# A change to a kernel

A Trainium2 kernel in raw Bass. Each change is traced through the code before it is run; then its result is given, and at the end why.

## The inputs

From the reference program:

~~~python
kernel_name = 'mk_conv_preact_d2_conv_nchw64_2e1203'
~~~

The reference program's inputs, by name, type and shape:

~~~text
x: float32 [8, 64, 256, 256]
L0_conv_weights1: float32 [64, 64, 32, 32]
L0_conv_weights2: float32 [64, 64, 32, 32]
L1_conv_Wq: float32 [64, 64]
L1_conv_bq: float32 [64]
L1_conv_Wk: float32 [64, 64]
L1_conv_bk: float32 [64]
L1_conv_Wv: float32 [64, 64]
L1_conv_bv: float32 [64]
L1_conv_Wo: float32 [8, 64]
L1_conv_bo: float32 [8]
~~~

## The kernel

This version passes the check below.

~~~python
from contextlib import ExitStack
import concourse.bass as bass
import numpy as np
from concourse import mybir
F32 = mybir.dt.float32
I32 = mybir.dt.int32
U32 = mybir.dt.uint32
ALU = mybir.AluOpType
ACT = mybir.ActivationFunctionType
AX = mybir.AxisListType
P = 128
B, C, H, W = 8, 64, 256, 256
MODES = 32
KH = 2 * MODES
R = 4
GP = 512
J = GP // P
GROUPS = H * W // GP
GROUP_BITS = GROUPS.bit_length() - 1
NG = J * R
SEG = GROUPS // 4
TURN = 8
RX = 8
RR = 4
RP = 4
EPS = 1e-5
KV = 2 * C
QO = C + 2 * R
C_DR = 0
C_DC = C_DR + 2 * KH
C_DH = C_DC + 2 * MODES
C_DW = C_DH + 2 * P
C_ID = C_DW + W
C_GX = C_ID + P
C_GY = C_GX + NG
C_GM = C_GY + GROUPS + 1
C_END = C_GM + P
def shape_constants():
    t = np.zeros((P, C_END), np.float64)
    kh = np.concatenate([np.arange(MODES), np.arange(H - MODES, H)])
    kw = np.arange(MODES)
    p = np.arange(P)
    def weight(k, n):
        return np.where((k == 0) | (k == n - 1), 1.0, 2.0)
    def cosine(a, b, n):
        return np.cos(np.pi * ((a * b) % (2 * (n - 1))) / (n - 1))
    for j in range(2):
        h = 2 * p + j
        t[:, C_DR + j * KH:C_DR + (j + 1) * KH] = weight(h, H)[:, None] * cosine(h[:, None], kh[None, :], H)
        t[0:KH, C_DH + j * P:C_DH + (j + 1) * P] = weight(kh, H)[:, None] * cosine(kh[:, None], h[None, :], H)
        w = P * j + p
        t[:, C_DC + j * MODES:C_DC + (j + 1) * MODES] = weight(w, W)[:, None] * cosine(w[:, None], kw[None, :], W)
    t[0:MODES, C_DW:C_DW + W] = weight(kw, W)[:, None] * cosine(kw[:, None], np.arange(W)[None, :], W)
    t[KH:2 * KH, C_DH:C_DW] = t[0:KH, C_DH:C_DW]
    t[MODES:2 * MODES, C_DW:C_ID] = t[0:MODES, C_DW:C_ID]
    t[:, C_ID:C_ID + P] = np.eye(P)
    px = J * p[:, None] + np.arange(J)[None, :]
    t[:, C_GX:C_GX + NG] = np.repeat(px % W, R, axis=1)
    s = np.arange(GROUPS + 1) % GROUPS
    t[:, C_GY:C_GY + GROUPS + 1] = (GP // W) * s[None, :] + (J * p // W)[:, None]
    c = np.arange(C)
    same = (c[:, None] // 2 == c[None, :] // 2) / (2.0 * H * W)
    t[0:C, C_GM:C_GM + P] = np.concatenate([same, same], axis=1)
    return t.astype(np.float32)
def batches(eng, body):
    body(0, 0)
    with eng.Fori(0, (B - 2) // 2) as i:
        body(2 * i + 1, 1)
        body(2 * i + 2, 0)
    body(B - 1, 1)
def slots(eng, body, first=False, last=False, count=SEG):
    turns = count // TURN
    lo, hi = (1 if first else 0), (turns - 1 if last else turns)
    if first:
        for u in range(TURN):
            body(u, u)
    with eng.Fori(lo, hi) as t:
        for u in range(TURN):
            body(TURN * t + u, u)
    if last:
        for u in range(TURN):
            body(TURN * (turns - 1) + u, u)
def uses(s, u, ring):
    return (s - u) // TURN * (TURN // ring) + u // ring + 1
def is_end(s):
    return isinstance(s, int) and s == SEG
def reached(s, lag):
    return not isinstance(s, int) or s >= lag
def value(eng, v):
    return v if isinstance(v, int) else eng.to_reg(v)
def at_least(eng, sem, value):
    if isinstance(value, int) and value <= 0:
        return
    eng.wait_ge(sem, value)
def spectral_conv_and_sampled_attention(nc, x, w1, w2, Wq, bq, Wk, bk, Wv, bv, Wo, bo, consts, out):
    ctx = ExitStack()
    with ctx:
        def sb(name, shape, dt=F32):
            return ctx.enter_context(nc.sbuf_tensor(name, shape, dt))
        def sem(name):
            return ctx.enter_context(nc.semaphore(name))
        def sems(name, n):
            return [sem(f"{name}{i}") for i in range(n)]
        x1 = nc.dram_tensor("x1", (B * GROUPS, C, GP), F32, kind="Internal").ap()
        tab = [nc.dram_tensor(f"kv_rows{i}", (H * W, KV), F32, kind="Internal").ap() for i in range(2)]
        x_planes = x.rearrange("b c (p j) w -> (b c) p (j w)", j=2)
        out_v = out.rearrange("b c (s g) w -> b c s (g w)", s=GROUPS)
        w_modes = [w.rearrange("i o x y -> i o (x y)") for w in (w1, w2)]
        tab_v = [t.rearrange("(g p j) c -> g p (j c)", p=P, j=J) for t in tab]
        cst = sb("cst", [P, C_END])
        Dr = cst[:, C_DR:C_DC].rearrange("p (j k) -> p j k", j=2)
        Dc = cst[:, C_DC:C_DH].rearrange("p (v k) -> p v k", v=2)
        Dh = cst[:, C_DH:C_DW].rearrange("k (j p) -> k j p", j=2)
        Dw = cst[0:2 * MODES, C_DW:C_ID]
        ident = cst[:, C_ID:C_GX]
        gridx = cst[:, C_GX:C_GY]
        gridy = cst[:, C_GY:C_GM]
        gmean = cst[0:C, C_GM:C_END]
        ones = sb("ones", [P, P])
        wb = sb("wb", [C + 1, 3, C + 1])
        wob = sb("wob", [2 * R, C + 1])
        woT = sb("woT", [C + 1, 2 * R])
        waug = sb("waug", [C + 1, KV + QO])
        norm = sb("norm", [C + 1, C + 1])
        wkv = sb("wkv", [C + 1, KV])
        wqo = sb("wqo", [C + 1, 2, QO])
        xg = sb("xg", [C + 1, RX, GP])
        qs = sb("qs", [P, RR, J * C])
        idx = sb("idx", [P, RR, NG], U32)
        pos = sb("pos", [P, 2, NG])
        posi = sb("posi", [P, 2, NG], I32)
        posr = sb("posr", [P, 2, NG])
        above = sb("above", [P, 2, NG])
        rows = sb("rows", [P, RR, NG, KV])
        prod = sb("prod", [P, NG, C])
        pv = prod
        score = sb("score", [P, NG])
        attn = sb("attn", [P, NG])
        xa = sb("xa", [P, RP, 2, GP])
        T1 = sb("T1", [P, 2, KH, C])
        T1s = sb("T1s", [P, 2, 2, C])
        wm = sb("wm", [P, 2, C, 2 * MODES])
        xds = sb("xds", [P, 2, MODES, 2])
        ofs = sb("ofs", [C, 2, MODES])
        V = sb("V", [MODES, C, 2, MODES])
        Vs = sb("Vs", [2 * MODES, 2, KH])
        x1o = sb("x1o", [P, 2, 2, GP])
        xd = sb("xd", [C + 1, 2, 4, GP])
        kvs = sb("kvs", [P, 2, 4, J * KV])
        Us = kvs[:, 0, 0:2, 0:W]
        bn = sb("bn", [P, C, 6])
        bnv = bn[:, :, :].rearrange("p c (e k) -> p c e k", e=2)
        msq = sb("msq", [P, C, 2])
        msqs = sb("msqs", [P, C])
        st = sb("st", [P, 2 * C])
        cs = sb("cs", [C, 2])
        gs = sb("gs", [P, 2])
        mm = sb("mm", [P, 1])
        var = sb("var", [P, 1])
        vare = sb("vare", [P, 1])
        std = sb("std", [P, 1])
        rstd = sb("rstd", [P, 1])
        meanc = norm[0:C, 0:C]
        def bank(name):
            return ctx.enter_context(nc.psum_tensor(name, [P, 512], F32))
        ps_qo = [bank("ps_qo0"), bank("ps_qo1")]
        ps_y = bank("ps_y")
        ps_m = bank("ps_m")
        ps_b = [bank(f"ps_b{i}") for i in range(4)]
        PM_SUM, PM_GS, PM_MB, PM_W = 0, 4, 64, 128
        consts_loaded = sem("consts_loaded")
        weights_loaded = sem("weights_loaded")
        memsets_done = sem("memsets_done")
        w_transposed = sem("w_transposed")
        w_copied = sem("w_copied")
        xg_loaded = sems("xg_loaded", RX)
        qo_ready = sem("qo_ready")
        q_copied = sem("q_copied")
        pos_step = sem("pos_step")
        idx_ready = sem("idx_ready")
        gathered = [sems(f"gathered{u}_", 2) for u in range(RR)]
        prod_done = sem("prod_done")
        score_ready = sem("score_ready")
        attn_ready = sem("attn_ready")
        pv_ready = sem("pv_ready")
        y_ready = sem("y_ready")
        out_ready = sem("out_ready")
        out_stored = sems("out_stored", RX)
        xa_loaded = sems("xa_loaded", RP)
        rowdct_done = sem("rowdct_done")
        xa_used = sem("xa_used")
        t1_written = sem("t1_written")
        t1_adjusted = sem("t1_adjusted")
        bn_done = sem("bn_done")
        wm_loaded = sems("wm_loaded", 2)
        t1_staged = sem("t1_staged")
        coldct_done = sem("coldct_done")
        xds_ready = sem("xds_ready")
        mixed = sem("mixed")
        ofs_ready = sem("ofs_ready")
        of_transposed = sem("of_transposed")
        v_written = sem("v_written")
        v_staged = sem("v_staged")
        u_ready = sem("u_ready")
        us_ready = sem("us_ready")
        plane_ready = sem("plane_ready")
        x1_written = sem("x1_written")
        x1_stored = sems("x1_stored", 2)
        xd_loaded = sems("xd_loaded", 2)
        kv_ready = sem("kv_ready")
        kv_copied = sem("kv_copied")
        kv_stored = sems("kv_stored", 2)
        mean_raw = sem("mean_raw")
        stat_step = sem("stat_step")
        sums_ready = sem("sums_ready")
        std_ready = sem("std_ready")
        mean_spread = sem("mean_spread")
        norm_ready = sem("norm_ready")
        wn_ready = sem("wn_ready")
        wkvqo_ready = sem("wkvqo_ready")
        STAT_STEPS = 11
        def lead(eng):
            eng.wait_ge(consts_loaded, 16)
        block = ctx.enter_context(nc.Block())
        @block.sync
        def _(sp):
            sp.dma_start(cst[:, :], consts).then_inc(consts_loaded, 16)
            for i, (w, b) in enumerate(((Wk, bk), (Wv, bv), (Wq, bq))):
                sp.dma_start(wb[0:C, i, 0:C], w).then_inc(weights_loaded, 16)
                sp.dma_start(wb[0:C, i, C:C + 1], b.rearrange("(n o) -> n o", o=1)).then_inc(weights_loaded, 16)
            sp.dma_start(wob[:, 0:C], Wo).then_inc(weights_loaded, 16)
            sp.dma_start(wob[:, C:C + 1], bo.rearrange("(n o) -> n o", o=1)).then_inc(weights_loaded, 16)
            def load_planes(n, s, u, again):
                k = 2 * SEG * n + SEG * again + s
                used, read = value(sp, k - RP + 1), value(sp, SEG * n + (SEG if again else s - RP + 1))
                lead(sp)
                at_least(sp, xa_used, used)
                at_least(sp, rowdct_done, read)
                sp.dma_start(xa[:, u % RP, :, :], x_planes[bass.ds(C * n + 2 * s, 2), :, :].rearrange("i p f -> p i f")
                             ).then_inc(xa_loaded[u % RP], 16)
            def load_mixing(n, s, u):
                if u % 2 == 0:
                    at_least(sp, mixed, SEG * n + s - 2)
                    for half in range(2):
                        sp.dma_start(wm[C * half:C * (half + 1), u // 2 % 2, :, :],
                                     w_modes[half][:, :, bass.ds(MODES * s, 2 * MODES)]).then_inc(wm_loaded[u // 2 % 2], 16)
            def load_groups(n, s, u):
                at_least(sp, kv_ready, GROUPS * n + 4 * s - 4)
                sp.dma_start(xd[0:C, u % 2, :, :], x1[bass.ds(GROUPS * n + 4 * s, 4), :, :].rearrange("g c f -> c g f")
                             ).then_inc(xd_loaded[u % 2], 16)
            def x1_complete(n):
                for k in range(2):
                    sp.wait_ge(x1_stored[k], 16 * (SEG // 2) * (n + 1))
            def load_x1(G, u):
                at_least(sp, out_stored[u], 16 * (uses(G, u, RX) - 1))
                sp.dma_start(xg[0:C, u, :], x1[bass.ds(G, 1), :, :].rearrange("g c f -> c (g f)")
                             ).then_inc(xg_loaded[u], 16)
            def store_out(G, u):
                ready = value(sp, G + 1)
                lead(sp)
                sp.wait_ge(out_ready, ready)
                b, s = G >> GROUP_BITS, G & (GROUPS - 1)
                if not isinstance(G, int):
                    b = b.with_bounds(max_val=B - 1)
                sp.dma_start(out_v[bass.ds(b, 1), :, bass.ds(s, 1), :].rearrange("b c s f -> c (b s f)"),
                             xg[0:C, u, :]).then_inc(out_stored[u], 16)
            def store_and_load(G, u, load=True):
                if not isinstance(G, int) or G >= 4:
                    store_out(G - 4, (u - 4) % TURN)
                if load:
                    load_x1(G + 2, (u + 2) % TURN)
            slots(sp, lambda s, u: load_planes(0, s, u, 0), first=True)
            slots(sp, lambda s, u: load_mixing(0, s, u), first=True)
            slots(sp, lambda s, u: load_planes(0, s, u, 1), first=True)
            x1_complete(0)
            load_x1(0, 0)
            load_x1(1, 1)
            slots(sp, lambda s, u: load_groups(0, s, u), first=True)
            def batch(b, par):
                n = b + 1
                G0 = GROUPS * b
                if isinstance(b, int) and b == B - 1:
                    def slot(s, u):
                        store_and_load(G0 + s, u, load=not (isinstance(s, int) and s >= GROUPS - 2))
                    slots(sp, slot, last=True, count=GROUPS)
                    return
                def slot_a(s, u):
                    store_and_load(G0 + s, u)
                    load_planes(n, s, u, 0)
                def slot_b(s, u):
                    store_and_load(G0 + SEG + s, u)
                    load_mixing(n, s, u)
                def slot_c(s, u):
                    store_and_load(G0 + 2 * SEG + s, u)
                    load_planes(n, s, u, 1)
                def slot_d(s, u):
                    store_and_load(G0 + 3 * SEG + s, u)
                    if isinstance(s, int) and s == 0:
                        x1_complete(n)
                    load_groups(n, s, u)
                slots(sp, slot_a, first=isinstance(b, int) and b == 0)
                slots(sp, slot_b)
                slots(sp, slot_c)
                slots(sp, slot_d, first=True)
            batches(sp, batch)
            for G in range(B * GROUPS - 4, B * GROUPS):
                store_out(G, G % RX)
            for u in range(RX):
                sp.wait_ge(out_stored[u], 16 * B * GROUPS // RX)
        @block.gpsimd
        def _(pool):
            def gather(G, u, par):
                ready, used = value(pool, G + 1), value(pool, G - RR + 1)
                lead(pool)
                pool.wait_ge(idx_ready, ready)
                at_least(pool, pv_ready, used)
                for k in range(NG):
                    nc.gpsimd.indirect_dma_start(
                        out=rows[:, u % RR, k, :], out_offset=None, in_=tab[par],
                        in_offset=bass.IndirectOffsetOnAxis(ap=idx[:, u % RR, k:k + 1], axis=0),
                    ).then_inc(gathered[u % RR][k * 2 // NG], 16)
            def batch(b, par):
                stored = value(pool, 16 * (SEG // 2) * (b + 1))
                lead(pool)
                for k in range(2):
                    pool.wait_ge(kv_stored[k], stored)
                slots(pool, lambda s, u: gather(GROUPS * b + s, u, par),
                      first=isinstance(b, int) and b == 0, count=GROUPS)
            batches(pool, batch)
        @block.tensor
        def _(pe):
            mm_ = nc.tensor.matmul
            pe.wait_ge(consts_loaded, 16)
            def rowdct(n, s, u):
                k = SEG * n + s
                at_least(pe, t1_written, k - 1)
                at_least(pe, kv_copied, GROUPS * n)
                pe.wait_ge(xa_loaded[u % RP], 16 * (2 * SEG // RP * n + uses(s, u, RP)))
                T = ps_b[u % 2][:, 0:4 * KH].rearrange("w (v i k) -> w v i k", v=2, i=2)
                for v in range(2):
                    for i in range(2):
                        for j in range(2):
                            a = j * W + v * P
                            last = mm_(T[:, v, i, :], xa[:, u % RP, i, a:a + P], Dr[:, j, :], start=(j == 0), stop=(j == 1))
                last.then_inc(rowdct_done, 1)
            def coldct(n, s, u):
                k = SEG * n + s
                pe.wait_ge(t1_staged, k + 1)
                at_least(pe, xds_ready, 2 * k)
                for half in range(2):
                    for v in range(2):
                        last = mm_(ps_b[0][C * half:C * (half + 1), 0:MODES], T1s[:, v, half, :], Dc[:, v, :],
                                   start=(v == 0), stop=(v == 1))
                last.then_inc(coldct_done, 1)
            def mix(n, s, u):
                k = SEG * n + s
                scaled, loaded = value(pe, 2 * (k + 1)), value(pe, 32 * (SEG // 4 * n + uses(s, u, 4)))
                kept = value(pe, k)
                lead(pe)
                pe.wait_ge(xds_ready, scaled)
                pe.wait_ge(wm_loaded[u // 2 % 2], loaded)
                at_least(pe, ofs_ready, kept)
                for kw in range(MODES):
                    last = mm_(ps_b[1][0:C, 2 * kw:2 * kw + 2], wm[:, u // 2 % 2, :, MODES * (u % 2) + kw],
                               xds[:, u % 2, kw, :], start=True, stop=True)
                last.then_inc(mixed, 1)
            def modes_to_partitions(n, s):
                kept, left = value(pe, SEG * n + s + 1), value(pe, SEG * n + s)
                lead(pe)
                pe.wait_ge(ofs_ready, kept)
                at_least(pe, v_written, left)
                for half in range(2):
                    last = nc.tensor.transpose(ps_b[2][0:MODES, C * half:C * (half + 1)], ofs[:, half, :], ident[0:C, 0:C])
                last.then_inc(of_transposed, 1)
            def stage_b(n, s, u):
                if not is_end(s):
                    coldct(n, s, u)
                if reached(s, 2):
                    modes_to_partitions(n, s - 2)
                if reached(s, 1):
                    mix(n, s - 1, (u - 1) % TURN)
                if is_end(s):
                    modes_to_partitions(n, SEG - 1)
            def columns(n, s, u):
                k = SEG * n + s
                pe.wait_ge(v_staged, k + 1)
                at_least(pe, us_ready, k)
                mm_(ps_b[0][:, 0:W], Vs[:, :, :].rearrange("m i k -> m (i k)"), Dw, start=True, stop=True).then_inc(u_ready, 1)
            def planes(n, s, u):
                k = SEG * n + s
                pe.wait_ge(us_ready, k + 1)
                for i in range(2):
                    at_least(pe, x1_written, 2 * k - 1 + i)
                    h = slice(KH * i, KH * (i + 1))
                    for j in range(2):
                        last = mm_(ps_b[1 + i][:, W * j:W * (j + 1)], Dh[h, j, :], Us[h, u % 2, :], start=True, stop=True)
                    last.then_inc(plane_ready, 1)
            def stage_c(n, s, u):
                if not is_end(s):
                    columns(n, s, u)
                if reached(s, 1):
                    planes(n, s - 1, (u - 1) % TURN)
            def kv(n, s, u):
                pe.wait_ge(xd_loaded[u % 2], 16 * (SEG // 2 * n + uses(s, u, 2)))
                for i in range(4):
                    at_least(pe, kv_copied, GROUPS * n + 4 * s + i - 3)
                    px = xd[:, u % 2, i, :].rearrange("c (p j) -> c j p", j=J)
                    for j in range(J):
                        last = mm_(ps_b[i][:, KV * j:KV * (j + 1)], px[:, j, :], wkv[:, :], start=True, stop=True)
                    last.then_inc(kv_ready, 1)
            def statistic(f):
                pe.wait_ge(stat_step, STAT_STEPS * f + 5)
                for q in range(2):
                    last = mm_(ps_m[0:C, PM_SUM + q:PM_SUM + q + 1], st[:, C * q:C * (q + 1)], ones[:, 0:1],
                               start=True, stop=True)
                last.then_inc(sums_ready, 1)
                pe.wait_ge(stat_step, STAT_STEPS * f + 6)
                mm_(ps_m[:, PM_GS:PM_GS + 2], gmean, cs[:, :], start=True, stop=True).then_inc(sums_ready, 1)
            def spread_mean(n):
                pe.wait_ge(mean_spread, 2 * n + 1)
                mm_(ps_m[:, PM_MB:PM_MB + C], ones[0:C, :], meanc, start=True, stop=True).then_inc(mean_spread, 1)
            def normalised_weights(n):
                pe.wait_ge(norm_ready, 2 * (n + 1))
                mm_(ps_m[0:C + 1, PM_W:PM_W + KV + QO], norm[:, :], waug[:, :], start=True, stop=True).then_inc(wn_ready, 1)
            def front(G, u, par):
                at_least(pe, q_copied, G - 1)
                pe.wait_ge(xg_loaded[u], 16 * uses(G, u, RX))
                px = xg[:, u, :].rearrange("c (p j) -> c j p", j=J)
                for j in range(J):
                    last = mm_(ps_qo[u % 2][:, QO * j:QO * (j + 1)], px[:, j, :], wqo[:, par, :], start=True, stop=True)
                last.then_inc(qo_ready, 1)
            def finish(G, u):
                pe.wait_ge(pv_ready, G + 1)
                at_least(pe, out_ready, G)
                for j in range(J):
                    for r in range(R):
                        last = mm_(ps_y[0:C, P * j:P * (j + 1)], pv[:, R * j + r, :], ident,
                                   start=(r == 0), stop=(r == R - 1))
                last.then_inc(y_ready, 1)
            slots(pe, lambda s, u: rowdct(0, s, u), first=True)
            pe.wait_ge(weights_loaded, 16 * 8)
            pe.wait_ge(memsets_done, 10)
            for i in range(3):
                nc.tensor.transpose(ps_m[0:C + 1, C * i:C * (i + 1)], wb[0:C, i, :], ident[0:C, 0:C])
            nc.tensor.transpose(ps_m[0:C + 1, 3 * C:3 * C + 2 * R], wob[:, :], ident[0:2 * R, 0:2 * R]
                                ).then_inc(w_transposed, 1)
            pe.wait_ge(w_copied, 2)
            mm_(ps_m[0:C + 1, 256:256 + 2 * R], wb[:, 2, :], woT[:, :], start=True, stop=True).then_inc(w_transposed, 1)
            pe.wait_ge(w_copied, 3)
            statistic(0)
            spread_mean(0)
            slots(pe, lambda s, u: stage_b(0, s, u), first=True)
            stage_b(0, SEG, 0)
            slots(pe, lambda s, u: stage_c(0, s, u), first=True)
            stage_c(0, SEG, 0)
            statistic(1)
            normalised_weights(0)
            pe.wait_ge(wkvqo_ready, 2)
            front(0, 0, 0)
            slots(pe, lambda s, u: kv(0, s, u), first=True)
            def batch(b, par):
                n = b + 1
                G0 = GROUPS * b
                first = isinstance(b, int) and b == 0
                def main(G, u, wpar=par, has_next=True):
                    if has_next:
                        front(G + 1, (u + 1) % TURN, wpar)
                    if not isinstance(G, int) or G >= 2:
                        finish(G - 2, (u - 2) % TURN)
                if isinstance(b, int) and b == B - 1:
                    slots(pe, lambda s, u: main(G0 + s, u, has_next=not (isinstance(s, int) and s == GROUPS - 1)),
                          last=True, count=GROUPS)
                    return
                def slot_a(s, u):
                    main(G0 + s, u)
                    rowdct(n, s, u)
                def slot_b(s, u):
                    main(G0 + SEG + s, u)
                    stage_b(n, s, u)
                def slot_c(s, u):
                    main(G0 + 2 * SEG + s, u)
                    stage_c(n, s, u)
                def slot_d(s, u):
                    main(G0 + 3 * SEG + s, u, 1 - par if isinstance(s, int) and s == SEG - 1 else par)
                    kv(n, s, u)
                slots(pe, slot_a, first=first)
                statistic(2 * n)
                spread_mean(n)
                slots(pe, slot_b, first=True)
                stage_b(n, SEG, 0)
                slots(pe, slot_c, first=True)
                stage_c(n, SEG, 0)
                statistic(2 * n + 1)
                normalised_weights(n)
                ready = value(pe, 2 * (n + 1))
                lead(pe)
                pe.wait_ge(wkvqo_ready, ready)
                slots(pe, slot_d, last=True)
            batches(pe, batch)
            finish(B * GROUPS - 2, TURN - 2)
            finish(B * GROUPS - 1, TURN - 1)
        @block.vector
        def _(dve):
            v_ = nc.vector
            v_.memset(ones[:, :], 1.0).then_inc(memsets_done, 1)
            v_.memset(xg[C:C + 1, :, :], 1.0).then_inc(memsets_done, 1)
            v_.memset(xd[C:C + 1, :, :, :], 1.0).then_inc(memsets_done, 1)
            v_.memset(norm[C:C + 1, 0:C], 0.0).then_inc(memsets_done, 1)
            v_.memset(norm[C:C + 1, C:C + 1], 1.0).then_inc(memsets_done, 1)
            v_.memset(wb[C:C + 1, :, 0:C], 0.0).then_inc(memsets_done, 1)
            v_.memset(wb[C:C + 1, :, C:C + 1], 1.0).then_inc(memsets_done, 1)
            v_.memset(idx[:, :, :], 0).then_inc(memsets_done, 1)
            v_.memset(xds[:, :, :, :], 0.0).then_inc(memsets_done, 1)
            v_.memset(Vs[:, :, :], 0.0).then_inc(memsets_done, 1)
            dve.wait_ge(memsets_done, 10)
            dve.wait_ge(consts_loaded, 16)
            def plane_statistics(n, s, phase, planes):
                for i in range(2):
                    last = v_.bn_stats(bn[:, bass.ds(2 * s + i, 1), :].rearrange("p c k -> p (c k)"), planes[:, i, :])
                    last.then_inc(bn_done, 1)
                return last
            def rowdct_statistics(n, s, u):
                dve.wait_ge(xa_loaded[u % RP], 16 * (2 * SEG // RP * n + uses(s, u, RP)))
                plane_statistics(n, s, 0, xa[:, u % RP, :, :])
                dve.wait_ge(bn_done, 4 * SEG * n + 2 * s + 2)
                dve.sem_inc(xa_used, 1)
            def scale_spectrum(n, s, u):
                k = SEG * n + s
                dve.wait_ge(coldct_done, k + 1)
                at_least(dve, mixed, k - 1)
                for half in range(2):
                    h = slice(C * half, C * (half + 1))
                    v_.tensor_scalar(xds[h, u % 2, :, half], ps_b[0][h, 0:MODES], rstd[h, 0:1], None, op0=ALU.mult)\
                        .then_inc(xds_ready, 1)
            def add_planes(n, s, u):
                k = SEG * n + s
                dve.wait_ge(xa_loaded[u % RP], 16 * (2 * SEG // RP * n + SEG // RP + uses(s, u, RP)))
                at_least(dve, x1_stored[u % 2], 16 * (SEG // 2 * n + uses(s, u, 2) - 1))
                for i in range(2):
                    dve.wait_ge(plane_ready, 2 * k + 1 + i)
                    v_.tensor_tensor(x1o[:, u % 2, i, :], ps_b[1 + i][:, :], xa[:, u % RP, i, :], op=ALU.add)\
                        .then_inc(x1_written, 1)
                dve.wait_ge(x1_written, 2 * k + 2)
                dve.sem_inc(xa_used, 1)
                plane_statistics(n, s, 1, x1o[:, u % 2, :, :])
            def stage_c(n, s, u):
                if reached(s, 1):
                    add_planes(n, s - 1, (u - 1) % TURN)
            def statistic(n, phase):
                f = STAT_STEPS * (2 * n + phase)
                dve.wait_ge(bn_done, 2 * SEG * (2 * n + phase + 1))
                v_.tensor_tensor(msq[:, :, :], bnv[:, :, :, 1], bnv[:, :, :, 1], op=ALU.mult).then_inc(stat_step, 1)
                v_.tensor_tensor(st[:, 0:C], bnv[:, :, 0, 1], bnv[:, :, 1, 1], op=ALU.add).then_inc(stat_step, 1)
                v_.tensor_tensor(st[:, C:2 * C], bnv[:, :, 0, 2], bnv[:, :, 1, 2], op=ALU.add).then_inc(stat_step, 1)
                dve.wait_ge(stat_step, f + 3)
                v_.tensor_tensor(msqs[:, :], msq[:, :, 0], msq[:, :, 1], op=ALU.add).then_inc(stat_step, 1)
                dve.wait_ge(stat_step, f + 4)
                v_.scalar_tensor_tensor(out=st[:, C:2 * C], in0=msqs[:, :], scalar=float(GP // 2), in1=st[:, C:2 * C],
                                        op0=ALU.mult, op1=ALU.add).then_inc(stat_step, 1)
                dve.wait_ge(sums_ready, 2 * (2 * n + phase) + 1)
                v_.tensor_scalar(cs[:, 0:1], ps_m[0:C, PM_SUM:PM_SUM + 1], float(GP // 2), None, op0=ALU.mult)\
                    .then_inc(mean_raw, 1)
                v_.tensor_copy(cs[:, 1:2], ps_m[0:C, PM_SUM + 1:PM_SUM + 2]).then_inc(mean_raw, 1)
                dve.wait_ge(mean_raw, 2 * (2 * n + phase) + 2)
                dve.sem_inc(stat_step, 1)
                dve.wait_ge(sums_ready, 2 * (2 * n + phase) + 2)
                v_.tensor_copy(gs[:, :], ps_m[:, PM_GS:PM_GS + 2]).then_inc(stat_step, 1)
                dve.wait_ge(stat_step, f + 7)
                v_.tensor_tensor(mm[:, :], gs[:, 0:1], gs[:, 0:1], op=ALU.mult).then_inc(stat_step, 1)
                dve.wait_ge(stat_step, f + 8)
                v_.tensor_tensor(var[:, :], gs[:, 1:2], mm[:, :], op=ALU.subtract).then_inc(stat_step, 1)
                dve.wait_ge(stat_step, f + 9)
                v_.tensor_scalar(vare[:, :], var[:, :], 0.0, EPS, op0=ALU.max, op1=ALU.add).then_inc(stat_step, 1)
                dve.wait_ge(std_ready, 2 * n + phase + 1)
                v_.reciprocal(rstd[:, :], std[:, :]).then_inc(stat_step, 1)
                dve.wait_ge(stat_step, f + 11)
            def subtract_mean(n):
                v_.tensor_scalar(meanc, gmean[:, 0:C], cs[:, 0:1], None, op0=ALU.mult).then_inc(mean_spread, 1)
                dve.wait_ge(mean_spread, 2 * n + 2)
                dve.wait_ge(t1_written, SEG * (n + 1))
                for v in range(2):
                    v_.scalar_tensor_tensor(out=T1[:, v, 0, :], in0=ps_m[:, PM_MB:PM_MB + C], scalar=-2.0 * (H - 1),
                                            in1=T1[:, v, 0, :], op0=ALU.mult, op1=ALU.add).then_inc(t1_adjusted, 1)
            def normalisation(n):
                v_.tensor_scalar(norm[0:C, 0:C], ident[0:C, 0:C], rstd[0:C, 0:1], None, op0=ALU.mult)\
                    .then_inc(norm_ready, 1)
                v_.scalar_tensor_tensor(out=norm[0:C, C:C + 1], in0=gs[0:C, 0:1], scalar=-1.0, in1=rstd[0:C, :],
                                        op0=ALU.mult, op1=ALU.mult).then_inc(norm_ready, 1)
            def front(G, s, u):
                off = ps_qo[u % 2][:, 0:QO * J].rearrange("p (j q) -> p j q", j=J)[:, :, C:QO]\
                    .rearrange("p j (r a) -> p j r a", a=2)
                px = pos[:, 0, :].rearrange("p (j r) -> p j r", j=J)
                py = pos[:, 1, :].rearrange("p (j r) -> p j r", j=J)
                dve.wait_ge(qo_ready, G + 1)
                v_.tensor_tensor(px, off[:, :, :, 0], gridx.rearrange("p (j r) -> p j r", j=J), op=ALU.add)\
                    .then_inc(pos_step, 1)
                v_.tensor_scalar(py, off[:, :, :, 1], gridy[:, bass.ds(s, 1)], None, op0=ALU.add).then_inc(pos_step, 1)
                dve.wait_ge(pos_step, 7 * G + 2)
                v_.tensor_scalar(pos[:, :, :], pos[:, :, :], 0.0, float(W - 1), op0=ALU.max, op1=ALU.min)\
                    .then_inc(pos_step, 1)
                dve.wait_ge(pos_step, 7 * G + 3)
                v_.tensor_copy(posi[:, :, :], pos[:, :, :]).then_inc(pos_step, 1)
                dve.wait_ge(pos_step, 7 * G + 4)
                v_.tensor_copy(posr[:, :, :], posi[:, :, :]).then_inc(pos_step, 1)
                dve.wait_ge(pos_step, 7 * G + 5)
                v_.tensor_tensor(above[:, :, :], posr[:, :, :], pos[:, :, :], op=ALU.is_gt).then_inc(pos_step, 1)
                dve.wait_ge(pos_step, 7 * G + 6)
                v_.tensor_tensor(posr[:, :, :], posr[:, :, :], above[:, :, :], op=ALU.subtract).then_inc(pos_step, 1)
                dve.wait_ge(pos_step, 7 * G + 7)
                v_.scalar_tensor_tensor(out=idx[:, u % RR, :], in0=posr[:, 1, :], scalar=float(W), in1=posr[:, 0, :],
                                        op0=ALU.mult, op1=ALU.add).then_inc(idx_ready, 1)
            def attend(G, u):
                v = u % RR
                for k in range(2):
                    dve.wait_ge(gathered[v][k], 16 * (NG // 2) * uses(G, u, RR))
                dve.wait_ge(q_copied, G + 1)
                q = qs[:, v, :].rearrange("p (j c) -> p j c", j=J).unsqueeze(2).broadcast_to([P, J, R, C])
                v_.tensor_tensor(prod[:, :, :].rearrange("p (j r) c -> p j r c", j=J),
                                 rows[:, v, :, 0:C].rearrange("p (j r) c -> p j r c", j=J), q, op=ALU.mult)\
                    .then_inc(prod_done, 1)
                dve.wait_ge(prod_done, G + 1)
                v_.tensor_reduce(score[:, :], prod[:, :, :], axis=AX.X, op=ALU.add).then_inc(score_ready, 1)
                dve.wait_ge(attn_ready, G + 1)
                v_.tensor_tensor(pv[:, :, :], rows[:, v, :, C:KV],
                                 attn[:, :].unsqueeze(2).broadcast_to([P, NG, C]), op=ALU.mult).then_inc(pv_ready, 1)
            def finish(G, u):
                dve.wait_ge(y_ready, G + 1)
                x1_px = xg[0:C, u, :].rearrange("c (p j) -> c j p", j=J)
                v_.tensor_tensor(x1_px, ps_y[0:C, :].rearrange("c (j p) -> c j p", j=J), x1_px, op=ALU.add)\
                    .then_inc(out_ready, 1)
            slots(dve, lambda s, u: rowdct_statistics(0, s, u), first=True)
            statistic(0, 0)
            subtract_mean(0)
            slots(dve, lambda s, u: scale_spectrum(0, s, u), first=True)
            slots(dve, lambda s, u: stage_c(0, s, u), first=True)
            stage_c(0, SEG, 0)
            statistic(0, 1)
            normalisation(0)
            front(0, 0, 0)
            def batch(b, par):
                n = b + 1
                G0 = GROUPS * b
                first = isinstance(b, int) and b == 0
                def main(s, u, prepare=None, has_next=True):
                    G = G0 + s
                    if has_next:
                        front(G + 1, s + 1, (u + 1) % TURN)
                    if prepare:
                        prepare()
                    if not isinstance(G, int) or G >= 2:
                        finish(G - 2, (u - 2) % TURN)
                    if not isinstance(G, int) or G >= 1:
                        attend(G - 1, (u - 1) % TURN)
                if isinstance(b, int) and b == B - 1:
                    slots(dve, lambda s, u: main(s, u, None, not (isinstance(s, int) and s == GROUPS - 1)),
                          last=True, count=GROUPS)
                    return
                def slot_a(s, u):
                    main(s, u, lambda: rowdct_statistics(n, s, u))
                def slot_b(s, u):
                    main(SEG + s, u, lambda: scale_spectrum(n, s, u))
                def slot_c(s, u):
                    main(2 * SEG + s, u, lambda: stage_c(n, s, u))
                slots(dve, slot_a, first=first)
                statistic(n, 0)
                subtract_mean(n)
                slots(dve, slot_b)
                slots(dve, slot_c, first=True)
                stage_c(n, SEG, 0)
                statistic(n, 1)
                normalisation(n)
                slots(dve, lambda s, u: main(3 * SEG + s, u))
            batches(dve, batch)
            finish(B * GROUPS - 2, TURN - 2)
            attend(B * GROUPS - 1, TURN - 1)
            finish(B * GROUPS - 1, TURN - 1)
        @block.scalar
        def _(act):
            def copy(o, i):
                return nc.scalar.activation(o, i, ACT.Copy)
            def keep_rowdct(n, s, u):
                act.wait_ge(rowdct_done, SEG * n + s + 1)
                for i in range(2):
                    last = copy(T1[:, :, :, bass.ds(2 * s + i, 1)].rearrange("w v k c -> w v (k c)"),
                                ps_b[u % 2][:, 0:4 * KH].rearrange("w (v i k) -> w v i k", v=2, i=2)[:, :, i, :])
                last.then_inc(t1_written, 1)
            def stage_rows(n, s):
                k = SEG * n + s
                at_least(act, coldct_done, k)
                for half in range(2):
                    last = copy(T1s[:, :, half, :], T1[:, :, bass.ds(MODES * half + s, 1), :].rearrange("w v k c -> w v (k c)"))
                last.then_inc(t1_staged, 1)
            def keep_mixed(n, s):
                k = SEG * n + s
                act.wait_ge(mixed, k + 1)
                at_least(act, of_transposed, k)
                copy(ofs[:, :, :], ps_b[1][0:C, 0:2 * MODES].rearrange("o (m h) -> o h m", h=2)).then_inc(ofs_ready, 1)
            def keep_modes(n, s):
                act.wait_ge(of_transposed, SEG * n + s + 1)
                copy(V[:, :, :, bass.ds(s, 1)].rearrange("m o h k -> m h (o k)"),
                     ps_b[2][0:MODES, 0:P].rearrange("m (h o) -> m h o", h=2)).then_inc(v_written, 1)
            def stage_b(n, s, u):
                if not is_end(s):
                    stage_rows(n, s)
                if reached(s, 2):
                    keep_modes(n, s - 2)
                if reached(s, 1):
                    keep_mixed(n, s - 1)
                if is_end(s):
                    keep_modes(n, SEG - 1)
            def stage_channels(n, s, u):
                k = SEG * n + s
                act.wait_ge(memsets_done, 10)
                at_least(act, u_ready, k)
                for i in range(2):
                    last = copy(Vs[MODES * i:MODES * (i + 1), i, :],
                                V[:, bass.ds(2 * s + i, 1), :, :].rearrange("m o h k -> m (o h k)"))
                last.then_inc(v_staged, 1)
            def keep_columns(n, s, u):
                k = SEG * n + s
                act.wait_ge(u_ready, k + 1)
                at_least(act, plane_ready, 2 * (k - 1))
                copy(Us[:, u % 2, :], ps_b[0][:, 0:W]).then_inc(us_ready, 1)
            def store_x1(n, s, u):
                k = SEG * n + s
                act.wait_ge(x1_written, 2 * k + 2)
                act.dma_start(x1[bass.ds(GROUPS * n, GROUPS), bass.ds(2 * s, 2), :], x1o[:, u % 2, :, :])\
                    .then_inc(x1_stored[u % 2], 16)
            def stage_c(n, s, u):
                if not is_end(s):
                    stage_channels(n, s, u)
                if reached(s, 2):
                    store_x1(n, s - 2, (u - 2) % TURN)
                if not is_end(s):
                    keep_columns(n, s, u)
                else:
                    store_x1(n, SEG - 1, TURN - 1)
            def before_c(n):
                act.wait_ge(v_written, SEG * (n + 1))
                for k in range(2):
                    at_least(act, kv_stored[k], 16 * (SEG // 2) * n)
            def keep_kv(n, s, u, par):
                at_least(act, kv_stored[u % 2], 16 * (SEG // 2 * n + uses(s, u, 2) - 1))
                for i in range(4):
                    act.wait_ge(kv_ready, GROUPS * n + 4 * s + i + 1)
                    copy(kvs[:, u % 2, i, :], ps_b[i][:, :]).then_inc(kv_copied, 1)
                act.wait_ge(kv_copied, GROUPS * n + 4 * s + 4)
                act.dma_start(tab_v[par][bass.ds(4 * s, 4), :, :].rearrange("g p f -> p g f"), kvs[:, u % 2, :, :])\
                    .then_inc(kv_stored[u % 2], 16)
            def deviation(n, phase):
                act.wait_ge(stat_step, STAT_STEPS * (2 * n + phase) + 10)
                nc.scalar.activation(std[:, :], vare[:, :], ACT.Sqrt).then_inc(std_ready, 1)
            def keep_weights(n, par):
                act.wait_ge(wn_ready, n + 1)
                copy(wkv[:, :], ps_m[0:C + 1, PM_W:PM_W + KV]).then_inc(wkvqo_ready, 1)
                copy(wqo[:, par, :], ps_m[0:C + 1, PM_W + KV:PM_W + KV + QO]).then_inc(wkvqo_ready, 1)
            def front(G, u):
                act.wait_ge(qo_ready, G + 1)
                act.wait_ge(pos_step, 7 * G + 2)
                at_least(act, prod_done, G - RR + 1)
                copy(qs[:, u % RR, :].rearrange("p (j c) -> p j c", j=J),
                     ps_qo[u % 2][:, 0:QO * J].rearrange("p (j q) -> p j q", j=J)[:, :, 0:C]).then_inc(q_copied, 1)
            def attend(G):
                act.wait_ge(score_ready, G + 1)
                nc.scalar.activation(attn[:, :], score[:, :], ACT.Sigmoid, scale=float(C) ** -0.5)\
                    .then_inc(attn_ready, 1)
            slots(act, lambda s, u: keep_rowdct(0, s, u), first=True)
            act.wait_ge(w_transposed, 1)
            copy(waug[:, 0:3 * C], ps_m[0:C + 1, 0:3 * C]).then_inc(w_copied, 1)
            copy(woT[:, :], ps_m[0:C + 1, 3 * C:3 * C + 2 * R]).then_inc(w_copied, 1)
            act.wait_ge(w_transposed, 2)
            copy(waug[:, 3 * C:3 * C + 2 * R], ps_m[0:C + 1, 256:256 + 2 * R]).then_inc(w_copied, 1)
            deviation(0, 0)
            act.wait_ge(t1_adjusted, 2)
            slots(act, lambda s, u: stage_b(0, s, u), first=True)
            stage_b(0, SEG, 0)
            before_c(0)
            slots(act, lambda s, u: stage_c(0, s, u), first=True)
            stage_c(0, SEG, 0)
            deviation(0, 1)
            keep_weights(0, 0)
            front(0, 0)
            slots(act, lambda s, u: keep_kv(0, s, u, 0), first=True)
            def batch(b, par):
                n = b + 1
                G0 = GROUPS * b
                first = isinstance(b, int) and b == 0
                def main(G, u, prepare=None, has_next=True):
                    if has_next:
                        front(G + 1, (u + 1) % TURN)
                    if prepare:
                        prepare()
                    if not isinstance(G, int) or G >= 1:
                        attend(G - 1)
                if isinstance(b, int) and b == B - 1:
                    slots(act, lambda s, u: main(G0 + s, u, None, not (isinstance(s, int) and s == GROUPS - 1)),
                          last=True, count=GROUPS)
                    return
                def slot_a(s, u):
                    main(G0 + s, u, lambda: keep_rowdct(n, s, u))
                def slot_b(s, u):
                    main(G0 + SEG + s, u, lambda: stage_b(n, s, u))
                def slot_c(s, u):
                    main(G0 + 2 * SEG + s, u, lambda: stage_c(n, s, u))
                def slot_d(s, u):
                    main(G0 + 3 * SEG + s, u, lambda: keep_kv(n, s, u, 1 - par))
                slots(act, slot_a, first=first)
                deviation(n, 0)
                act.wait_ge(t1_adjusted, 2 * (n + 1))
                slots(act, slot_b, first=True)
                stage_b(n, SEG, 0)
                before_c(n)
                slots(act, slot_c, first=True)
                stage_c(n, SEG, 0)
                deviation(n, 1)
                keep_weights(n, 1 - par)
                slots(act, slot_d)
            batches(act, batch)
            attend(B * GROUPS - 1)
_INS = ["x", "L0_conv_weights1", "L0_conv_weights2", "L1_conv_Wq", "L1_conv_bq", "L1_conv_Wk", "L1_conv_bk",
        "L1_conv_Wv", "L1_conv_bv", "L1_conv_Wo", "L1_conv_bo"]
def kernel(**inputs):
    import numpy as _np
    import concourse.bacc as _bacc
    from concourse import mybir as _mybir
    from concourse.bass_utils import run_bass_kernel_spmd as _run
    nc = _bacc.Bacc("TRN2", target_bir_lowering=False, num_devices=1)
    arrays, args = {}, []
    named = [(n, _np.ascontiguousarray(inputs[n])) for n in _INS] + [("constants", shape_constants())]
    for name, a in named:
        arrays[f"in_{name}"] = a
        args.append(nc.dram_tensor(f"in_{name}", a.shape, _mybir.dt.from_np(a.dtype), kind="ExternalInput").ap())
    args.append(nc.dram_tensor("out_x", (B, C, H, W), _mybir.dt.float32, kind="ExternalOutput").ap())
    spectral_conv_and_sampled_attention(nc, *args)
    r = _run(nc, [arrays], core_ids=[0])
    return r.results[0]["out_x"]
~~~

## The check

Each version is built for the chip and then run in the instruction-level simulator with its race detector on. The run must end, and the outputs must be finite and agree with the reference within bounds. A version can fail by a data race, a semaphore race, a deadlock, NaN or inf, wrong values, a read of memory that it has not written, or a refusal by the build. The simulator fills memory that was never written with NaN and refuses most reads of bytes that still belong to an earlier tile.

## Change 1, to the kernel above

~~~diff
--- before.py
+++ after.py
@@ -125,7 +125,6 @@
         wkv = sb("wkv", [C + 1, KV])
         wqo = sb("wqo", [C + 1, 2, QO])
         xg = sb("xg", [C + 1, RX, GP])
-        qs = sb("qs", [P, RR, J * C])
         idx = sb("idx", [P, RR, NG], U32)
         pos = sb("pos", [P, 2, NG])
         posi = sb("posi", [P, 2, NG], I32)
@@ -134,8 +133,8 @@
         rows = sb("rows", [P, RR, NG, KV])
         prod = sb("prod", [P, NG, C])
         pv = prod
+        ysum = sb("ysum", [P, J, C])
         score = sb("score", [P, NG])
-        attn = sb("attn", [P, NG])
         xa = sb("xa", [P, RP, 2, GP])
         T1 = sb("T1", [P, 2, KH, C])
         T1s = sb("T1s", [P, 2, 2, C])
@@ -167,7 +166,9 @@
         ps_y = bank("ps_y")
         ps_m = bank("ps_m")
         ps_b = [bank(f"ps_b{i}") for i in range(4)]
-        PM_SUM, PM_GS, PM_MB, PM_W = 0, 4, 64, 128
+        PM_SUM, PM_GS, PM_MB, PM_W, PM_ATTN = 0, 4, 64, 128, 480
+        qs = ps_b[3][:, :].rearrange("p (v q) -> p v q", v=2)
+        attn = ps_m[:, PM_ATTN:PM_ATTN + NG]
         consts_loaded = sem("consts_loaded")
         weights_loaded = sem("weights_loaded")
         memsets_done = sem("memsets_done")
@@ -182,7 +183,8 @@
         prod_done = sem("prod_done")
         score_ready = sem("score_ready")
         attn_ready = sem("attn_ready")
-        pv_ready = sem("pv_ready")
+        pv_done = sem("pv_done")
+        y_summed = sem("y_summed")
         y_ready = sem("y_ready")
         out_ready = sem("out_ready")
         out_stored = sems("out_stored", RX)
@@ -313,7 +315,7 @@
                 ready, used = value(pool, G + 1), value(pool, G - RR + 1)
                 lead(pool)
                 pool.wait_ge(idx_ready, ready)
-                at_least(pool, pv_ready, used)
+                at_least(pool, pv_done, used)
                 for k in range(NG):
                     nc.gpsimd.indirect_dma_start(
                         out=rows[:, u % RR, k, :], out_offset=None, in_=tab[par],
@@ -403,10 +405,10 @@
             def kv(n, s, u):
                 pe.wait_ge(xd_loaded[u % 2], 16 * (SEG // 2 * n + uses(s, u, 2)))
                 for i in range(4):
-                    at_least(pe, kv_copied, GROUPS * n + 4 * s + i - 3)
+                    at_least(pe, kv_copied, GROUPS * n + 4 * s + i - 1)
                     px = xd[:, u % 2, i, :].rearrange("c (p j) -> c j p", j=J)
                     for j in range(J):
-                        last = mm_(ps_b[i][:, KV * j:KV * (j + 1)], px[:, j, :], wkv[:, :], start=True, stop=True)
+                        last = mm_(ps_b[i % 2][:, KV * j:KV * (j + 1)], px[:, j, :], wkv[:, :], start=True, stop=True)
                     last.then_inc(kv_ready, 1)
             def statistic(f):
                 pe.wait_ge(stat_step, STAT_STEPS * f + 5)
@@ -430,12 +432,10 @@
                     last = mm_(ps_qo[u % 2][:, QO * j:QO * (j + 1)], px[:, j, :], wqo[:, par, :], start=True, stop=True)
                 last.then_inc(qo_ready, 1)
             def finish(G, u):
-                pe.wait_ge(pv_ready, G + 1)
+                pe.wait_ge(y_summed, G + 1)
                 at_least(pe, out_ready, G)
                 for j in range(J):
-                    for r in range(R):
-                        last = mm_(ps_y[0:C, P * j:P * (j + 1)], pv[:, R * j + r, :], ident,
-                                   start=(r == 0), stop=(r == R - 1))
+                    last = nc.tensor.transpose(ps_y[0:C, P * j:P * (j + 1)], ysum[:, j, :], ident)
                 last.then_inc(y_ready, 1)
             slots(pe, lambda s, u: rowdct(0, s, u), first=True)
             pe.wait_ge(weights_loaded, 16 * 8)
@@ -614,7 +614,7 @@
                 for k in range(2):
                     dve.wait_ge(gathered[v][k], 16 * (NG // 2) * uses(G, u, RR))
                 dve.wait_ge(q_copied, G + 1)
-                q = qs[:, v, :].rearrange("p (j c) -> p j c", j=J).unsqueeze(2).broadcast_to([P, J, R, C])
+                q = qs[:, u % 2, :].rearrange("p (j c) -> p j c", j=J).unsqueeze(2).broadcast_to([P, J, R, C])
                 v_.tensor_tensor(prod[:, :, :].rearrange("p (j r) c -> p j r c", j=J),
                                  rows[:, v, :, 0:C].rearrange("p (j r) c -> p j r c", j=J), q, op=ALU.mult)\
                     .then_inc(prod_done, 1)
@@ -622,7 +622,10 @@
                 v_.tensor_reduce(score[:, :], prod[:, :, :], axis=AX.X, op=ALU.add).then_inc(score_ready, 1)
                 dve.wait_ge(attn_ready, G + 1)
                 v_.tensor_tensor(pv[:, :, :], rows[:, v, :, C:KV],
-                                 attn[:, :].unsqueeze(2).broadcast_to([P, NG, C]), op=ALU.mult).then_inc(pv_ready, 1)
+                                 attn.unsqueeze(2).broadcast_to([P, NG, C]), op=ALU.mult).then_inc(pv_done, 1)
+                dve.wait_ge(pv_done, G + 1)
+                v_.tensor_reduce(ysum[:, :, :], pv[:, :, :].rearrange("p (j r) c -> p j c r", j=J), axis=AX.X, op=ALU.add)\
+                    .then_inc(y_summed, 1)
             def finish(G, u):
                 dve.wait_ge(y_ready, G + 1)
                 x1_px = xg[0:C, u, :].rearrange("c (p j) -> c j p", j=J)
@@ -743,7 +746,7 @@
                 at_least(act, kv_stored[u % 2], 16 * (SEG // 2 * n + uses(s, u, 2) - 1))
                 for i in range(4):
                     act.wait_ge(kv_ready, GROUPS * n + 4 * s + i + 1)
-                    copy(kvs[:, u % 2, i, :], ps_b[i][:, :]).then_inc(kv_copied, 1)
+                    copy(kvs[:, u % 2, i, :], ps_b[i % 2][:, :]).then_inc(kv_copied, 1)
                 act.wait_ge(kv_copied, GROUPS * n + 4 * s + 4)
                 act.dma_start(tab_v[par][bass.ds(4 * s, 4), :, :].rearrange("g p f -> p g f"), kvs[:, u % 2, :, :])\
                     .then_inc(kv_stored[u % 2], 16)
@@ -757,12 +760,12 @@
             def front(G, u):
                 act.wait_ge(qo_ready, G + 1)
                 act.wait_ge(pos_step, 7 * G + 2)
-                at_least(act, prod_done, G - RR + 1)
-                copy(qs[:, u % RR, :].rearrange("p (j c) -> p j c", j=J),
+                at_least(act, prod_done, G - 1)
+                copy(qs[:, u % 2, :].rearrange("p (j c) -> p j c", j=J),
                      ps_qo[u % 2][:, 0:QO * J].rearrange("p (j q) -> p j q", j=J)[:, :, 0:C]).then_inc(q_copied, 1)
             def attend(G):
                 act.wait_ge(score_ready, G + 1)
-                nc.scalar.activation(attn[:, :], score[:, :], ACT.Sigmoid, scale=float(C) ** -0.5)\
+                nc.scalar.activation(attn, score[:, :], ACT.Sigmoid, scale=float(C) ** -0.5)\
                     .then_inc(attn_ready, 1)
             slots(act, lambda s, u: keep_rowdct(0, s, u), first=True)
             act.wait_ge(w_transposed, 1)
@@ -786,12 +789,12 @@
                 G0 = GROUPS * b
                 first = isinstance(b, int) and b == 0
                 def main(G, u, prepare=None, has_next=True):
-                    if has_next:
-                        front(G + 1, (u + 1) % TURN)
                     if prepare:
                         prepare()
                     if not isinstance(G, int) or G >= 1:
                         attend(G - 1)
+                    if has_next:
+                        front(G + 1, (u + 1) % TURN)
                 if isinstance(b, int) and b == B - 1:
                     slots(act, lambda s, u: main(G0 + s, u, None, not (isinstance(s, int) and s == GROUPS - 1)),
                           last=True, count=GROUPS)
~~~

### Trace

1. The diff, hunk by hunk.
- `qs` (SBUF, ring of 4) and SBUF `attn` go; `ysum` [128, 4, 64] arrives.
- `qs` becomes two 256-column halves of `ps_b[3]`; `attn` becomes `ps_m` columns 480..495.
- `pv_ready` is replaced by `pv_done` and `y_summed`; the Pool wait moves to `pv_done`.
- `kv` and `keep_kv` use `ps_b[i % 2]`; the lag goes from -3 to -1.
- PE `finish` becomes four transposes of `ysum`, behind `y_summed`.
- DVE `attend` reads `qs[:, u % 2, :]` and PSUM `attn`, then reduces `pv` into `ysum`.
- ACT `front` waits `prod_done` at G-1 and writes `qs[:, u % 2, :]`; ACT `attend` writes PSUM.
- ACT `main` now runs prepare, `attend(G-1)`, `front(G+1)`.

2. Space and legality. Per partition 4096+64 bytes leave SBUF and 1024 come in. No PSUM bank is added. The product has `rows` in SBUF and `qs` in PSUM; the `pv` product has `rows` in SBUF and `attn` in PSUM. The Trainium skill page on PSUM allows a VectorE instruction one PSUM tensor input, so both are legal. All new PSUM writes are fp32. Besides the DRAM table `tab[par]`, the gathers on Pool touch only `rows` and `idx`, both SBUF.

3. Arithmetic. The old `finish` summed pv[:, 4j+r, :] transposed over r. The new reduce views `p (j r) c -> p j c r`, so axis X adds r=0..3 with step 64, giving ysum[p, j, c]. `transpose(ps_y[0:C, 128j:128j+128], ysum[:, j, :], ident)` takes [128,64] to [64,128] with a 128-square identity. Same value, same columns. Each transpose writes its own columns and nothing accumulates across them.

4. Is `ysum` overwritten while PE reads it? DVE slot G runs `finish(G-2)`, which waits `y_ready` >= G-1: the transposes of group G-2 are complete. Only then does `attend(G-1)` write `ysum`. Slot 1 has no earlier reader. In the tail, `finish(1022)`, that is B*GROUPS-2 with B*GROUPS = 1024, precedes `attend(1023)`. Closed.

5. Is `prod` overwritten under the reduce? No DVE wait on `y_summed` exists. The product of group G follows `finish(G-1)`, whose `y_ready` >= G comes from PE after `y_summed` >= G, so the reduce of group G-1 has completed. The reduce of group G itself sits behind `dve.wait_ge(pv_done, G + 1)`. Closed in both directions. Slot 2, for instance: `finish(0)` waits `y_ready` 1, which needs `y_summed` 1.

6. `rows` ring: gather(G) waits `pv_done` >= G-3, so group G-4's multiply, the last reader of that slot, is done. For G=4 that is 1. `pv_done` has a single producer in order.

7. kv banks. Let m = 128n+4s+i; the bank is m % 2. Its last user is m-2, whose copy raises the count to m-1, and the wait is exactly `GROUPS*n+4s+i-1`. For m=2: count 1. For m=127: count 126. ACT copies in order, waiting `kv_ready` m+1. Before kv, `statistic(1)` follows all `add_planes`, and `us_ready` preceded planes, so banks 0 and 1 are drained. The next `rowdct` waits `kv_copied` >= 128n. Bank 3 has no PE writer left.

8. Deadlock by the tighter kv lag? PE in slot G now needs two copies from ACT's own slot G. ACT reaches `keep_kv` there after slot G-1's `attend(G-2)` and `front(G)`. Those need `score_ready` G-1, `qo_ready` G+1, `pos_step` 7G+2 and `prod_done` G-1, all from DVE slot G-1 or PE `main` of slot G-1. DVE slot G-1 needs `q_copied` G-1, made in ACT slot G-3, and `y_ready` G-2 from PE slot G-1's `finish(G-3)`, which precedes its kv. No edge returns to slot G.

9. ACT order. `front(G+1)` needs `prod_done` >= G, made by DVE `attend(G-1)` in slot G. It now stands after ACT `attend(G-1)`, which that same DVE block feeds, and DVE's `pv` needs only `attn_ready`. DVE `attend(G-1)` needs `q_copied` G, from ACT slot G-2. PE `front(G+1)` needs `q_copied` G, the same. Slot 0: `front(1)` has used=0, no wait. In stage b, PE `coldct(s)` needs `t1_staged` of ACT slot s, the first thing there. In stage c, `columns(s)` needs `v_staged`, also first; `keep_columns` then waits PE of that slot, which has passed `main` using slot G-1 results. No cycle.

10. `attn` in `ps_m` against PE statistics. After slot_a, PE writes `ps_m` only on `stat_step` 11f+5, issued by DVE after its last `pv_done` wait, so the last attn was written and read. ACT's next attend waits `stat_step` +10 and `t1_adjusted` 2(n+1), after `spread_mean` and its DVE reads. In phase 1, `keep_weights` waits `wn_ready` and reads columns 128..327 before slot_d attends. No matmul reaches columns 480..495, and `start` clears bits, not data. Between ACT write and DVE read no PE access to the bank occurs.

11. `qs` bytes. Half G%2 is rewritten by front(G+2), which waits `prod_done` >= G+1, that is group G's product. The read waits `q_copied` >= G+1. Each write fills all 256 columns before any read.

12. `qs` bank. Both halves lie in one bank. Can ACT `front(G+1)` write half (G+1)%2 while DVE `attend(G)` reads half G%2? DVE waits `q_copied` >= G+1, which is front(G) only. Apart from the first slot of a segment, in slots b and c the DVE prepare waits `coldct_done` or `plane_ready`, which depend on ACT's next slot, and in slots a, d and the last batch no wait orders the pair. The Trainium skill's PSUM page says a collision needs the same bank and quadrant in the same cycle.

13. Can they meet in time? ACT issues the copy directly behind the sigmoid of G-1; its `pos_step` and `prod_done` waits are already met, since DVE passed them before `score_ready` G. The copy moves 256 elements. Meanwhile DVE must run `pv` (1024 elements), the reduce (1024 more), eight small ops of `front(G+2)`, `finish(G-1)` over 512 elements behind a PE round trip, and only then read `qs`. The distance is several times the copy. Slot 0 lacks the sigmoid: there front(1) follows `keep_rowdct(1, 0)`, while `attend(0)` waits for sixteen indirect gathers, DVE front(2) and a plane load. The accesses stay apart on the timed schedule, on disjoint bytes, yet the gap is a matter of time and not of a semaphore.

14. Weighing. Byte ordering, counts, values and slot dependencies close. The riskiest new access is the ACT copy into `ps_b[3]` beside DVE's read of the other half; bytes are held by `at_least(act, prod_done, G - 1)`, and the bank only by distance in time. A checker that demands a semaphore order per bank would report a bank conflict; a checker that looks at bytes or at real overlap would not. The forecast is a pass, with that conflict as the main alternative.

Verdict before the run: it passes the check (chance of passing: 64 in 100).

### Result

The version failed with a data race.

~~~text
PsumBankConflict: PSUM bank conflict (core 0): DVE READ(ps_b3) and the earlier Activation WRITE(ps_b3) both use PSUM bank 7, partitions 0-31, and nothing orders them: the earlier instruction is Activation instruction #491 and engine DVE is only synchronized with Activation instructions through #487.
Prior Instruction I-31540 : ACT Activation wait:S[pos_step]>=9 out=[dt.float32@ps_b3_set+256:[[512, 128], [1, 256]]] in=[dt.float32@ps_qo1_set:[[512, 128], [72, 4], [1, 64]], 0, 1, 0] func=ActivationFunctionType.Copy  update:S[q_copied]++1
Current Instruction I-19874 : DVE TensorTensor wait:S[q_copied]>=1 out=[dt.float32@prod_set:[[1024, 128], [1, 1024]]] in=[dt.float32@rows_set:[[8192, 128], [128, 16], [1, 64]], dt.float32@ps_b3_set:[[512, 128], [64, 4], [0, 4], [1, 64]]] op=AluOpType.mult  update:S[prod_done]++1
~~~

## Trying a fix

Steps 12 and 13 found this: the Activation copy to `ps_b3_set+256`, waiting `pos_step` >= 9, is `front(1)`; the DVE product waiting `q_copied` >= 1 is `attend(0)`. The repair must put `front(G+1)` before the product of G; `prod_done` already holds its other side.

~~~diff
--- before.py
+++ after.py
@@ -614,5 +614,5 @@
                 for k in range(2):
                     dve.wait_ge(gathered[v][k], 16 * (NG // 2) * uses(G, u, RR))
-                dve.wait_ge(q_copied, G + 1)
+                dve.wait_ge(q_copied, min(G + 2, B * GROUPS) if isinstance(G, int) else G + 2)
                 q = qs[:, u % 2, :].rearrange("p (j c) -> p j c", j=J).unsqueeze(2).broadcast_to([P, J, R, C])
                 v_.tensor_tensor(prod[:, :, :].rearrange("p (j r) c -> p j r c", j=J),
~~~

Copy G+1 now lies after product G-1 and before product G, so bank 7 has one user at a time. DVE slot G waits for the copy at the end of ACT slot G-1, which needs nothing from DVE slot G. The last product waits for 1024, the final count. The risks are one more register value for the changed count, and a second conflict, perhaps on `ps_m`, hidden so far; its accesses appear ordered by `score_ready`, `attn_ready` and `stat_step`. Chance of passing: 87 in 100.

The patched version passed the check.

The run confirms that the fault is gone and that no second conflict or deadlock shows; it proves nothing on a chip, where the patched version was not run. The added wait cures the fault. It gives up the overlap of one group's product with the copy of the next. Moving `qs` back to SBUF would also mend it, but would give up that part of the change.

## Why change 1 failed

The rule that decides is the Trainium skill's on PSUM: guard by bank × quadrant, not by address. Disjoint halves of `ps_b[3]` are therefore not enough. In the first kernel `qs` was an SBUF ring, where no bank rule applies.

On a chip, the page says an actual overlap raises `PSUM_COLLISION` and mostly spoils the read. Whether these two would overlap in time is not run; the code leaves it possible.

The trace in hindsight. Step 12 found the pair, and step 13 let it go: "the gap is a matter of time and not of a semaphore". Relying on that gap assumes that the checker judges real overlap, though it asks for an order. Step 14 named the alternative, a checker that "demands a semaphore order per bank", and ranked it second.

The printed code decides slot 0. DVE's `attend(0)` runs in slot 1, behind `qo_ready`, a plane load, `gathered` and `q_copied` >= 1. None of these needs `front(1)`, so the pair has no order there.

Step 10's placement of `attn` in `ps_m` closes by semaphores, and the patched version passed with that placement unchanged.

To carry over. When a buffer moves from SBUF into a PSUM bank, check that semaphores, directly or through a chain, order every two accesses that different engines make to one quadrant of that bank, reads included. Disjoint columns and distance in time do not supply that order.
